# Whole kernel: cross-attention plus ternary FFN block, hand-synchronised on five engines with an eight-step software pipeline over 64 batches

A Trainium2 kernel in raw Bass, reviewed for correctness before it was run.

## The reference

~~~python
import numpy as np
import jax
import jax.numpy as jnp
def _softmax(x, axis=-1):
    return jax.nn.softmax(x, axis=axis)
def _gelu(x):
    return jax.nn.gelu(x, approximate=True)
def _silu(x):
    return jax.nn.silu(x)
def _sigmoid(x):
    return jax.nn.sigmoid(x)
def _layernorm(x, axis=-1, eps=1e-05):
    m = jnp.mean(x, axis=axis, keepdims=True)
    v = jnp.var(x, axis=axis, keepdims=True)
    return (x - m) / jnp.sqrt(v + eps)
def _scatter_add(tgt, idx, src, axis=0):
    return tgt.at[idx].add(src)
def _segment_sum(src, seg, n):
    return jax.ops.segment_sum(src, seg, n)
kernel_name = 'mk_xattn_ffn_d1_seqx_r8_ecbbb5'
def setup_inputs(seed: int=0):
    np.random.seed(seed)
    _w = jnp.asarray
    def _rec_inputs():
        import jax
        import jax.numpy as jnp
        _rk = jax.random.key(seed)
        x = -0.000125 + 0.9999 * jax.random.normal(jax.random.fold_in(_rk, 1), (64, 128, 128), jnp.float32)
        _lenS = 128 - jax.random.randint(jax.random.fold_in(_rk, 7), (64,), 0, max(1, 128 // 4) + 1, jnp.int32)
        _lenS2 = 77 - jax.random.randint(jax.random.fold_in(_rk, 8), (64,), 0, max(1, 77 // 4) + 1, jnp.int32)
        _ctx_768P = jax.random.normal(jax.random.fold_in(_rk, 11), (64, 16, 96), jnp.float32)
        _ctx_768c = jax.random.dirichlet(jax.random.fold_in(_rk, 511), 0.3 * jnp.ones((16,), jnp.float32), (64, 77))
        _ctx_768t = jnp.einsum('bsk,bkd->bsd', _ctx_768c, _ctx_768P)
        _ctx_768t = _ctx_768t * jax.lax.rsqrt(jnp.mean(jnp.square(_ctx_768t)) + 1e-12) * 0.953939
        ctx_768 = 0.00272024 + 0.999456 * (_ctx_768t + 0.3 * jax.random.normal(jax.random.fold_in(_rk, 611), (64, 77, 96), jnp.float32))
        return (x, ctx_768)
    x, ctx_768 = _rec_inputs()
    def _L0_xattn_setup():
        import jax, jax.numpy as jnp
        import numpy as np
        HEADS = 16
        DIM_HEAD = 64
        SCALE = DIM_HEAD ** (-0.5)
        QUERY_DIM = 128
        CONTEXT_DIM = 96
        INNER_DIM = HEADS * DIM_HEAD
        key = jax.random.key(seed)
        ks = jax.random.split(key, 7)
        B, Nq, Nk = (8, 512, 77)
        x = jax.random.normal(ks[0], (B, Nq, QUERY_DIM), dtype=jnp.float32)
        context = jax.random.normal(ks[1], (B, Nk, CONTEXT_DIM), dtype=jnp.float32)
        Wq = jax.random.normal(ks[2], (QUERY_DIM, INNER_DIM), dtype=jnp.float32) * QUERY_DIM ** (-0.5)
        Wk = jax.random.normal(ks[3], (CONTEXT_DIM, INNER_DIM), dtype=jnp.float32) * CONTEXT_DIM ** (-0.5)
        Wv = jax.random.normal(ks[4], (CONTEXT_DIM, INNER_DIM), dtype=jnp.float32) * CONTEXT_DIM ** (-0.5)
        Wo = jax.random.normal(ks[5], (INNER_DIM, QUERY_DIM), dtype=jnp.float32) * INNER_DIM ** (-0.5)
        bo = jnp.zeros((QUERY_DIM,), dtype=jnp.float32)
        return {'x': x, 'context': context, 'Wq': Wq, 'Wk': Wk, 'Wv': Wv, 'Wo': Wo, 'bo': bo}
    _L0_xattn_all = _L0_xattn_setup()
    _L0_xattn_in = {k: v for k, v in _L0_xattn_all.items() if k in ('Wq', 'Wk', 'Wv', 'Wo', 'bo')}
    del _L0_xattn_all
    def _L0_ffn_setup():
        import jax, jax.numpy as jnp
        import numpy as np
        HIDDEN = 128
        INNER = 512
        def _weight_quant(w):
            scale = 1.0 / jnp.clip(jnp.mean(jnp.abs(w)), 1e-05)
            wq = jnp.clip(jnp.round(w * scale), -1.0, 1.0) / scale
            return w + jax.lax.stop_gradient(wq - w)
        def _act_quant(x):
            scale = 127.0 / jnp.clip(jnp.max(jnp.abs(x), axis=-1, keepdims=True), 1e-05)
            xq = jnp.clip(jnp.round(x * scale), -128.0, 127.0) / scale
            return x + jax.lax.stop_gradient(xq - x)
        def _bitlinear(x, w):
            return jnp.einsum('bsi,oi->bso', _act_quant(x), _weight_quant(w))
        key = jax.random.key(seed)
        k0, k1, k2, k3 = jax.random.split(key, 4)
        x = jax.random.normal(k0, (4, 256, HIDDEN), dtype=jnp.float32)
        w_gate = jax.random.normal(k1, (INNER, HIDDEN), dtype=jnp.float32) / np.sqrt(HIDDEN)
        w_up = jax.random.normal(k2, (INNER, HIDDEN), dtype=jnp.float32) / np.sqrt(HIDDEN)
        w_down = jax.random.normal(k3, (HIDDEN, INNER), dtype=jnp.float32) / np.sqrt(INNER)
        return {'x': x, 'w_gate': w_gate, 'w_up': w_up, 'w_down': w_down}
    _L0_ffn_all = _L0_ffn_setup()
    _L0_ffn_in = {k: v for k, v in _L0_ffn_all.items() if k in ('w_gate', 'w_up', 'w_down')}
    del _L0_ffn_all
    return {'x': x, 'ctx_768': ctx_768, 'L0_xattn_Wq': _L0_xattn_in['Wq'], 'L0_xattn_Wk': _L0_xattn_in['Wk'], 'L0_xattn_Wv': _L0_xattn_in['Wv'], 'L0_xattn_Wo': _L0_xattn_in['Wo'], 'L0_xattn_bo': _L0_xattn_in['bo'], 'L0_ffn_w_gate': _L0_ffn_in['w_gate'], 'L0_ffn_w_up': _L0_ffn_in['w_up'], 'L0_ffn_w_down': _L0_ffn_in['w_down']}
def reference(x, ctx_768, L0_xattn_Wq, L0_xattn_Wk, L0_xattn_Wv, L0_xattn_Wo, L0_xattn_bo, L0_ffn_w_gate, L0_ffn_w_up, L0_ffn_w_down):
    import jax
    import jax.numpy as jnp
    def _L0_xattn_ref(x, context, Wq, Wk, Wv, Wo, bo):
        import jax, jax.numpy as jnp
        import numpy as np
        HEADS = 16
        DIM_HEAD = 64
        SCALE = DIM_HEAD ** (-0.5)
        QUERY_DIM = 128
        CONTEXT_DIM = 96
        INNER_DIM = HEADS * DIM_HEAD
        B, Nq, _ = x.shape
        Nk = context.shape[1]
        q = x @ Wq
        k = context @ Wk
        v = context @ Wv
        q = q.reshape(B, Nq, HEADS, DIM_HEAD).transpose(0, 2, 1, 3)
        k = k.reshape(B, Nk, HEADS, DIM_HEAD).transpose(0, 2, 1, 3)
        v = v.reshape(B, Nk, HEADS, DIM_HEAD).transpose(0, 2, 1, 3)
        sim = jnp.einsum('bhid,bhjd->bhij', q, k) * SCALE
        attn = jax.nn.softmax(sim, axis=-1)
        out = jnp.einsum('bhij,bhjd->bhid', attn, v)
        out = out.transpose(0, 2, 1, 3).reshape(B, Nq, INNER_DIM)
        return out @ Wo + bo
    def _L0_ffn_ref(x, w_gate, w_up, w_down):
        import jax, jax.numpy as jnp
        import numpy as np
        HIDDEN = 128
        INNER = 512
        def _weight_quant(w):
            scale = 1.0 / jnp.clip(jnp.mean(jnp.abs(w)), 1e-05)
            wq = jnp.clip(jnp.round(w * scale), -1.0, 1.0) / scale
            return w + jax.lax.stop_gradient(wq - w)
        def _act_quant(x):
            scale = 127.0 / jnp.clip(jnp.max(jnp.abs(x), axis=-1, keepdims=True), 1e-05)
            xq = jnp.clip(jnp.round(x * scale), -128.0, 127.0) / scale
            return x + jax.lax.stop_gradient(xq - x)
        def _bitlinear(x, w):
            return jnp.einsum('bsi,oi->bso', _act_quant(x), _weight_quant(w))
        gate = jax.nn.silu(_bitlinear(x, w_gate))
        up = _bitlinear(x, w_up)
        return _bitlinear(gate * up, w_down)
    x = x + _L0_xattn_ref(_layernorm(x, axis=-1), ctx_768, L0_xattn_Wq, L0_xattn_Wk, L0_xattn_Wv, L0_xattn_Wo, L0_xattn_bo)
    x = x + _L0_ffn_ref(_layernorm(x, axis=-1), L0_ffn_w_gate, L0_ffn_w_up, L0_ffn_w_down)
    return x
_drawn_inputs = setup_inputs
def setup_inputs(seed=0):
    import zlib
    import numpy as np
    out = dict(_drawn_inputs(seed))
    spreads = {'L0_xattn_bo': (0.0, 0.1)}
    factors = {}
    for name, (base, spread) in spreads.items():
        noise = np.random.default_rng([zlib.crc32(name.encode()), seed]).standard_normal(out[name].shape)
        drawn = base * np.exp(spread * noise) if base else spread * noise
        out[name] = jnp.asarray(drawn.astype(out[name].dtype))
    for name, factor in factors.items():
        out[name] = (out[name] * factor).astype(out[name].dtype)
    return out
~~~

## The kernel

A first version; none has passed the check yet.

The kernel folds Wq and Wk into one matrix per head and builds per-group key projections ahead of use. It runs attention, the residual, the second layer norm and the quantised FFN as a pipeline with a lag of four steps. Float32r operands are split into hi and lo halves so that three matmuls come close to fp32, and rounding is done by adding 1.5·2^23. Every hand-over is a counting semaphore; the first and last steps are unrolled and the middle runs in a `Fori` of eight batches per turn.

~~~python
from contextlib import ExitStack
import concourse.bass as bass
from concourse import mybir
F32 = mybir.dt.float32
F32R = mybir.dt.float32r
BF16 = mybir.dt.bfloat16
ALU = mybir.AluOpType
ACT = mybir.ActivationFunctionType
AX = mybir.AxisListType
BATCHES, TOKENS, DIM = 64, 128, 128
KEYS, CTX_DIM = 77, 96
HEADS, HEAD_DIM = 16, 64
HIDDEN = 512
INNER = HEADS * HEAD_DIM
KP = KEYS + 1
KROWS = 96
GROUP = 4
GROUPS = BATCHES // GROUP
UNROLL = 2 * GROUP
LAG = 4
OD = HEAD_DIM + 1
HC = 4
CHUNKS = HEADS // HC
EPS = 1e-5
QMAX = 127.0
TINY = 1e-5
ROUND = 1.5 * 2.0 ** 23
SCALE = HEAD_DIM ** -0.5
S_COLS = (6 * KP, 6 * KP, 4 * KP)
def later(i, n):
    return not isinstance(i, int) or i >= n
def runs(b):
    return not isinstance(b, int) or 0 <= b < BATCHES
def next_group(i):
    return not isinstance(i, int) or i < BATCHES - GROUP
def has_next(i):
    return not isinstance(i, int) or i < BATCHES - 1
def steps(eng, step):
    for i in range(UNROLL):
        step(i, i, i // GROUP, 0)
    with eng.Fori(1, BATCHES // UNROLL - 1) as turn:
        for j in range(UNROLL):
            step(turn * UNROLL + j, j, turn * 2 + j // GROUP, turn)
    for i in range(BATCHES - UNROLL, BATCHES + LAG):
        step(i, i % UNROLL, i // GROUP, i // UNROLL)
def build(nc, x_d, ctx_d, wq_d, wk_d, wv_d, wo_d, bo_d, wf_d, out_d):
    with ExitStack() as stack:
        def sb(name, shape, dt=F32):
            return stack.enter_context(nc.sbuf_tensor(name, shape, dt))
        def bank(name):
            return stack.enter_context(nc.psum_tensor(name, [128, 512], F32))
        def sem(name):
            return stack.enter_context(nc.semaphore(name))
        at_hi = sb("at_hi", [CTX_DIM, HEADS, DIM], F32R)
        at_lo = sb("at_lo", [CTX_DIM, HEADS, DIM], F32R)
        wv_hi = sb("wv_hi", [CTX_DIM, INNER], F32R)
        wv_lo = sb("wv_lo", [CTX_DIM, INNER], F32R)
        wo = sb("wo", [128, INNER // 128, DIM])
        bo = sb("bo", [128, DIM])
        tern = sb("tern", [128, 3, HIDDEN], BF16)
        ident = sb("ident", [128, 128])
        mean_ones = sb("mean_ones", [128, 128])
        minus_half = sb("minus_half", [128, GROUP])
        eps = sb("eps", [128, GROUP])
        wsum = sb("wsum", [128, 3])
        wmean = sb("wmean", [128, 3])
        wscale = sb("wscale", [128, 3])
        wdeq = sb("wdeq", [128, 4])
        x_in = sb("x_in", [128, 2, GROUP, DIM])
        xn = sb("xn", [128, 2, GROUP, DIM])
        xb = sb("xb", [128, 2, GROUP, DIM])
        ctx_in = sb("ctx_in", [CTX_DIM, 2, GROUP, KP])
        ctx_hi = sb("ctx_hi", [CTX_DIM, 2, GROUP, KP], F32R)
        ctx_lo = sb("ctx_lo", [CTX_DIM, 2, GROUP, KP], F32R)
        g_hi = sb("g_hi", [128, 2, GROUP, HEADS * KP], F32R)
        g_lo = sb("g_lo", [128, 2, GROUP, HEADS * KP], F32R)
        out_sb = sb("out_sb", [128, 2, GROUP, DIM])
        bst1 = sb("bst1", [128, 2, GROUP, 6])
        mv1 = sb("mv1", [128, 2, GROUP, 2])
        rstd1 = sb("rstd1", [128, 2, GROUP])
        xt_hi = sb("xt_hi", [128, 2, TOKENS], F32R)
        xt_lo = sb("xt_lo", [128, 2, TOKENS], F32R)
        rowmax = sb("rowmax", [128, 2, HEADS])
        prob = sb("prob", [128, 2, HEADS, KP])
        prob_t = sb("prob_t", [KROWS, HEADS, TOKENS])
        val = sb("val", [KROWS, 2, HEADS, OD])
        orcp = sb("orcp", [128, 2, HEADS])
        o_sb = sb("o_sb", [128, 2, INNER])
        ot_sb = sb("ot_sb", [128, INNER])
        x1 = sb("x1", [128, GROUP, DIM])
        bst2 = sb("bst2", [128, 2, 6])
        mv2 = sb("mv2", [128, 2, 2])
        rstd2 = sb("rstd2", [128, 2])
        x2n = sb("x2n", [128, DIM])
        xmax = sb("xmax", [128, 2])
        xstep = sb("xstep", [128, 2])
        xscale = sb("xscale", [128, 2])
        x2r = sb("x2r", [128, DIM])
        x2t = sb("x2t", [128, TOKENS], BF16)
        fdeq = sb("fdeq", [128, 2, 3])
        hbuf = sb("hbuf", [128, 4, HIDDEN])
        sig, gs, hh, hr = (hbuf[:, n, :] for n in range(4))
        hmax = sb("hmax", [128, 2])
        hstep = sb("hstep", [128, 2])
        hscale = sb("hscale", [128, 2])
        ddeq = sb("ddeq", [128, 2])
        ht = sb("ht", [128, HIDDEN], BF16)
        wq_raw = prob_t[0:HEAD_DIM, :, :]
        wk_raw = o_sb[0:HEAD_DIM, :, :].rearrange("p a n -> p (a n)")[:, 0:HEADS * CTX_DIM]\
            .rearrange("p (h d) -> p h d", h=HEADS)
        wv_raw = ot_sb[0:CTX_DIM, :]
        wf_raw = hbuf[:, 0:3, :]
        score_ps = stack.enter_context(nc.psum_tensor("score_ps", [128, 3, 512], F32))
        copy_ps = [bank("copy_ps0"), bank("copy_ps1")]
        vec_ps = [bank("vec_ps0"), bank("vec_ps1")]
        g_ps = bank("g_ps")
        COPY_USES = ["pt0", "pt1", "pt2", "pt3", "v0", "v1", "ot0", "ot1", "ht", "gate"]
        VEC_USES = ["o0", "o1", "o2", "o3", "x2t", "xnt", "y", "up", "down"]
        def copy_bank(use, j):
            return copy_ps[(COPY_USES.index(use) + j * len(COPY_USES)) % 2]
        def a_bank(c):
            return (copy_ps[0], copy_ps[1], vec_ps[1], g_ps)[c]
        def vec_bank(use, j):
            return vec_ps[(VEC_USES.index(use) + j * len(VEC_USES)) % 2]
        wq_loaded = sem("wq_loaded")
        wk_loaded = sem("wk_loaded")
        wv_loaded = sem("wv_loaded")
        wf_loaded = sem("wf_loaded")
        wo_loaded = sem("wo_loaded")
        bo_loaded = sem("bo_loaded")
        x_loaded = [sem("x_loaded0"), sem("x_loaded1")]
        ctx_loaded = [sem("ctx_loaded0"), sem("ctx_loaded1")]
        out_free = [sem("out_free0"), sem("out_free1")]
        consts = sem("consts")
        ident_ready = sem("ident_ready")
        padded = sem("padded")
        a_ready = sem("a_ready")
        at_hi_done = sem("at_hi_done")
        at_split = sem("at_split")
        wv_hi_done = sem("wv_hi_done")
        wv_split = sem("wv_split")
        wf_summed = sem("wf_summed")
        wmean_ready = sem("wmean_ready")
        wf_step = sem("wf_step")
        tern_ready = sem("tern_ready")
        s_ready = sem("s_ready")
        pt_ready = sem("pt_ready")
        v_ready = sem("v_ready")
        ot_ready = sem("ot_ready")
        ht_ready = sem("ht_ready")
        gate_ready = sem("gate_ready")
        up_ready = sem("up_ready")
        o_ready = sem("o_ready")
        x2t_ready = sem("x2t_ready")
        xnt_ready = sem("xnt_ready")
        y_ready = sem("y_ready")
        down_ready = sem("down_ready")
        g_ready = sem("g_ready")
        pt_copied = sem("pt_copied")
        v_copied = sem("v_copied")
        ot_copied = sem("ot_copied")
        ht_copied = sem("ht_copied")
        gate_exp_done = sem("gate_exp_done")
        h_rounded = sem("h_rounded")
        g_hi_done = sem("g_hi_done")
        exp_done = sem("exp_done")
        max_done = sem("max_done")
        s_shifted = sem("s_shifted")
        den_done = sem("den_done")
        o_scaled = sem("o_scaled")
        g_split = sem("g_split")
        eg1_done = sem("eg1_done")
        sig_done = sem("sig_done")
        gate_used = sem("gate_used")
        up_used = sem("up_used")
        hmax_done = sem("hmax_done")
        hstep_done = sem("hstep_done")
        hscale_done = sem("hscale_done")
        bst2_done = sem("bst2_done")
        mv2_done = sem("mv2_done")
        x2n_done = sem("x2n_done")
        xmax_done = sem("xmax_done")
        xstep_done = sem("xstep_done")
        xscale_done = sem("xscale_done")
        x2r_done = sem("x2r_done")
        x2t_copied = sem("x2t_copied")
        xt_hi_done = sem("xt_hi_done")
        xt_split = sem("xt_split")
        y_added = sem("y_added")
        down_added = sem("down_added")
        ctx_hi_done = sem("ctx_hi_done")
        ctx_split = sem("ctx_split")
        bst_seen = sem("bst_seen")
        bst1_done = sem("bst1_done")
        mv1_done = sem("mv1_done")
        var1_done = sem("var1_done")
        rstd1_done = sem("rstd1_done")
        xc_done = sem("xc_done")
        xn_done = sem("xn_done")
        xb_done = sem("xb_done")
        var2_done = sem("var2_done")
        rstd2_done = sem("rstd2_done")
        fdeq_done = sem("fdeq_done")
        ddeq_done = sem("ddeq_done")
        block = stack.enter_context(nc.Block())
        @block.sync
        def _(sp):
            def load_group(g, p):
                sp.dma_start(x_in[:, p, :, :], x_d[:, bass.ds(g * GROUP, GROUP), :]).then_inc(x_loaded[p], 16)
                sp.dma_start(ctx_in[:, p, :, :], ctx_d[:, bass.ds(g * GROUP, GROUP), :]).then_inc(ctx_loaded[p], 16)
            def load_over(g, p):
                sp.wait_ge(xb_done, g - 1)
                sp.wait_ge(ctx_split, g - 1)
                load_group(g, p)
            def store_group(g, p):
                sp.wait_ge(down_added, g * GROUP + GROUP)
                sp.dma_start(out_d[:, bass.ds(g * GROUP, GROUP), :], out_sb[:, p, :, :]).then_inc(out_free[p], 16)
            for p in range(2):
                sp.sem_inc(out_free[p], 16)
            sp.dma_start(wq_raw, wq_d).then_inc(wq_loaded, 16)
            sp.dma_start(wk_raw, wk_d).then_inc(wk_loaded, 16)
            load_group(0, 0)
            sp.dma_start(wv_raw, wv_d).then_inc(wv_loaded, 16)
            sp.dma_start(bo[:, :], bo_d.broadcast_to([128, DIM])).then_inc(bo_loaded, 16)
            sp.dma_start(wf_raw, wf_d).then_inc(wf_loaded, 16)
            sp.dma_start(wo[:, :, :], wo_d).then_inc(wo_loaded, 16)
            load_group(1, 1)
            load_over(2, 0)
            load_over(3, 1)
            with sp.Fori(2, GROUPS // 2) as pair:
                for p in range(2):
                    load_over(pair * 2 + p, p)
                    store_group(pair * 2 + (p - 4), p)
            for g in range(GROUPS - 4, GROUPS):
                store_group(g, g % 2)
            for p in range(2):
                sp.wait_ge(out_free[p], 16 + 16 * GROUPS // 2)
        @block.gpsimd
        def _(pool):
            pool.memset(ident[:, :], 0.0).then_inc(consts, 1)
            pool.memset(mean_ones[:, :], 1.0 / (DIM * HIDDEN)).then_inc(consts, 1)
            pool.memset(minus_half[:, :], -0.5).then_inc(consts, 1)
            pool.memset(eps[:, :], EPS).then_inc(consts, 1)
            pool.wait_ge(consts, 4)
            pool.affine_select(out=ident[:, :], in_=ident[:, :], compare_op=ALU.not_equal, fill=1.0,
                               base=0, pattern=[[-1, 128]], channel_multiplier=1).then_inc(ident_ready, 1)
            def norm_group(g, p):
                pool.wait_ge(mv1_done, g * GROUP + GROUP)
                pool.tensor_tensor(rstd1[:, p, :], mv1[:, p, :, 1], eps[:, :], ALU.add).then_inc(var1_done, 1)
                pool.wait_ge(var1_done, g + 1)
                pool.tensor_tensor(rstd1[:, p, :], rstd1[:, p, :], minus_half[:, :], ALU.pow)\
                    .then_inc(rstd1_done, 1)
                pool.wait_ge(rstd1_done, g + 1)
                whole = [128, GROUP, DIM]
                pool.tensor_tensor(xn[:, p, :, :], x_in[:, p, :, :], mv1[:, p, :, 0:1].broadcast_to(whole),
                                   ALU.subtract).then_inc(xc_done, 1)
                pool.wait_ge(xc_done, g + 1)
                pool.tensor_tensor(xn[:, p, :, :], xn[:, p, :, :], rstd1[:, p, :].unsqueeze(2).broadcast_to(whole),
                                   ALU.mult).then_inc(xn_done, 1)
            def add_bias(p):
                pool.tensor_tensor(xb[:, p, :, :], x_in[:, p, :, :],
                                   bo[:, :].unsqueeze(1).broadcast_to([128, GROUP, DIM]), ALU.add)\
                    .then_inc(xb_done, 1)
            norm_group(0, 0)
            pool.memset(prob[:, :, :, :], 0.0).then_inc(padded, 1)
            pool.memset(val[:, :, :, :], 0.0).then_inc(padded, 1)
            pool.wait_ge(padded, 2)
            pool.memset(val[:, :, :, HEAD_DIM:OD], 1.0).then_inc(padded, 1)
            pool.wait_ge(a_ready, HEADS // HC)
            pool.memset(prob_t[:, :, :], 0.0).then_inc(padded, 1)
            pool.wait_ge(bo_loaded, 16)
            add_bias(0)
            def step(i, j, g, turn):
                k, p = j % GROUP, (j // GROUP) % 2
                b, q = i - 3, (j - 3) % 2
                if runs(b):
                    pool.wait_ge(mv2_done, b + 1)
                    pool.tensor_tensor(rstd2[:, q:q + 1], mv2[:, q, 1:2], eps[:, 0:1], ALU.add).then_inc(var2_done, 1)
                    pool.wait_ge(var2_done, b + 1)
                    pool.tensor_tensor(rstd2[:, q:q + 1], rstd2[:, q:q + 1], minus_half[:, 0:1], ALU.pow)\
                        .then_inc(rstd2_done, 1)
                if k == 0 and next_group(i):
                    norm_group(g + 1, 1 - p)
                if k == 2 and next_group(i):
                    if later(i, GROUP):
                        pool.wait_ge(y_added, i - 2)
                    add_bias(1 - p)
                if runs(b):
                    pool.wait_ge(xstep_done, b + 1)
                    if later(i, 5):
                        pool.wait_ge(up_used, b - 1)
                    pool.tensor_tensor(fdeq[:, q, :], wdeq[:, 0:3], xstep[:, q:q + 1].broadcast_to([128, 3]), ALU.mult)\
                        .then_inc(fdeq_done, 1)
                b, q = i - 4, j % 2
                if runs(b):
                    pool.wait_ge(hstep_done, b + 1)
                    if later(i, 6):
                        pool.wait_ge(down_added, b - 1)
                    pool.tensor_tensor(ddeq[:, q:q + 1], wdeq[:, 3:4], hstep[:, q:q + 1], ALU.mult)\
                        .then_inc(ddeq_done, 1)
            steps(pool, step)
        @block.scalar
        def _(act):
            for c in range(HEADS // HC):
                act.wait_ge(a_ready, c + 1)
                act.activation(at_hi[:, c * HC:(c + 1) * HC, :], a_bank(c)[0:CTX_DIM, :]
                               .rearrange("p (h d) -> p h d", h=HC), ACT.Copy, scale=SCALE).then_inc(at_hi_done, 1)
            act.wait_ge(wv_loaded, 16)
            act.activation(wv_hi[:, :], wv_raw, ACT.Copy).then_inc(wv_hi_done, 1)
            act.wait_ge(padded, 4)
            def copy_g(n, p, h):
                act.wait_ge(g_ready, n + 1)
                act.activation(g_hi[:, p, :, h * KP:(h + 1) * KP], g_ps[:, 0:GROUP * KP]
                               .rearrange("p (b k) -> p b k", b=GROUP), ACT.Copy).then_inc(g_hi_done, 1)
            for h in range(HEADS):
                copy_g(h, 0, h)
            def step(i, j, g, turn):
                k, p = j % GROUP, (j // GROUP) % 2
                def copy_pt(c):
                    b = i - 1
                    if runs(b):
                        act.wait_ge(pt_ready, b * CHUNKS + c + 1)
                        act.activation(prob_t[0:KP, c * HC:(c + 1) * HC, :], copy_bank(f"pt{c}", j)[0:KP, :]
                                       .rearrange("p (h t) -> p h t", h=HC), ACT.Copy).then_inc(pt_copied, 1)
                def copy_next_g(n):
                    if next_group(i):
                        copy_g(i * GROUP + HEADS + n, 1 - p, k * HC + n)
                def copy_v(n):
                    if runs(i):
                        act.wait_ge(v_ready, i * 2 + n + 1)
                        act.activation(val[0:KP, j % 2, n * 8:(n + 1) * 8, 0:HEAD_DIM], copy_bank(f"v{n}", j)[0:KP, :]
                                       .rearrange("p (h d) -> p h d", d=HEAD_DIM), ACT.Copy).then_inc(v_copied, 1)
                def exp_scores(n, h0, h1):
                    if runs(i):
                        act.wait_ge(s_shifted, i * 2 + n + 1)
                        part = prob[:, j % 2, h0:h1, 0:KEYS]
                        act.activation(part, part, ACT.Exp).then_inc(exp_done, 1)
                copy_pt(0)
                copy_pt(1)
                copy_next_g(0)
                copy_pt(2)
                copy_next_g(1)
                copy_pt(3)
                if runs(i - 4):
                    q = j % 2
                    act.wait_ge(hscale_done, i - 3)
                    act.activation(hr, hh, ACT.Copy, scale=hscale[:, q:q + 1], bias=ROUND).then_inc(h_rounded, 1)
                copy_next_g(2)
                exp_scores(0, 0, 12)
                copy_v(0)
                exp_scores(1, 12, HEADS)
                copy_v(1)
                copy_next_g(3)
                if runs(i - 2):
                    for n in range(2):
                        act.wait_ge(ot_ready, (i - 2) * 2 + n + 1)
                        act.activation(ot_sb[:, n * 512:(n + 1) * 512], copy_bank(f"ot{n}", j)[:, :], ACT.Copy)\
                            .then_inc(ot_copied, 1)
                if runs(i - 4):
                    act.wait_ge(ht_ready, i - 3)
                    act.activation(ht[:, :], copy_bank("ht", j)[:, :], ACT.Copy, bias=-ROUND).then_inc(ht_copied, 1)
                if runs(i - 3):
                    q = (j - 3) % 2
                    act.wait_ge(gate_ready, i - 2)
                    act.wait_ge(fdeq_done, i - 2)
                    act.activation(sig, copy_bank("gate", j)[:, :], ACT.Exp, scale=fdeq[:, q, 0:1])\
                        .then_inc(gate_exp_done, 1)
            steps(act, step)
        @block.vector
        def _(dve):
            def split_ctx(g, p, loads):
                dve.wait_ge(ctx_loaded[p], loads * 16)
                dve.tensor_copy(ctx_hi[:, p, :, :], ctx_in[:, p, :, :]).then_inc(ctx_hi_done, 1)
                dve.wait_ge(ctx_hi_done, g + 1)
                dve.tensor_tensor(ctx_lo[:, p, :, :], ctx_in[:, p, :, :], ctx_hi[:, p, :, :].bitcast(F32),
                                  ALU.subtract).then_inc(ctx_split, 1)
            def stats_group(g, p, loads):
                dve.wait_ge(x_loaded[p], loads * 16)
                for k in range(GROUP):
                    dve.bn_stats(bst1[:, p, k, :], x_in[:, p, k, :]).then_inc(bst1_done, 1)
                dve.wait_ge(bst1_done, g * GROUP + GROUP)
                dve.sem_inc(bst_seen, 1)
                for k in range(GROUP):
                    dve.bn_aggr(mv1[:, p, k, :], bst1[:, p, k, :]).then_inc(mv1_done, 1)
            def split_g(n, p, h):
                dve.wait_ge(g_hi_done, n + 1)
                lo, hi = (t[:, p, :, h * KP:(h + 1) * KP] for t in (g_lo, g_hi))
                dve.tensor_tensor(lo, g_ps[:, 0:GROUP * KP].rearrange("p (b k) -> p b k", b=GROUP),
                                  hi.bitcast(F32), ALU.subtract).then_inc(g_split, 1)
            def split_xt(b, use_bank, q):
                dve.wait_ge(xnt_ready, b + 1)
                dve.tensor_copy(xt_hi[:, q, :], use_bank[:, 0:TOKENS]).then_inc(xt_hi_done, 1)
                dve.wait_ge(xt_hi_done, b + 1)
                dve.tensor_tensor(xt_lo[:, q, :], use_bank[:, 0:TOKENS], xt_hi[:, q, :].bitcast(F32),
                                  ALU.subtract).then_inc(xt_split, 1)
            split_ctx(0, 0, 1)
            stats_group(0, 0, 1)
            for c in range(HEADS // HC):
                dve.wait_ge(at_hi_done, c + 1)
                hs = slice(c * HC, (c + 1) * HC)
                dve.scalar_tensor_tensor(at_lo[:, hs, :], a_bank(c)[0:CTX_DIM, :]
                                         .rearrange("p (h d) -> p h d", h=HC), SCALE,
                                         at_hi[:, hs, :].bitcast(F32), ALU.mult, ALU.subtract).then_inc(at_split, 1)
            dve.wait_ge(wv_hi_done, 1)
            dve.tensor_tensor(wv_lo[:, :], wv_raw, wv_hi[:, :].bitcast(F32), ALU.subtract).then_inc(wv_split, 1)
            split_xt(0, vec_bank("xnt", -1), 0)
            dve.wait_ge(wf_loaded, 16)
            dve.tensor_reduce(out=wsum[:, :], in_=wf_raw, axis=AX.X, op=ALU.add, apply_absolute_value=True)\
                .then_inc(wf_summed, 1)
            for h in range(HEADS):
                split_g(h, 0, h)
            dve.wait_ge(wmean_ready, 1)
            dve.tensor_scalar(wmean[:, :], vec_ps[1][:, 0:3], TINY, None, ALU.max).then_inc(wf_step, 1)
            dve.wait_ge(wf_step, 1)
            dve.reciprocal(wscale[:, :], wmean[:, :]).then_inc(wf_step, 1)
            dve.tensor_scalar(wdeq[:, 0:1], wmean[:, 0:1], -1.0, None, ALU.mult).then_inc(wf_step, 1)
            dve.tensor_copy(wdeq[:, 1:4], wmean[:, :]).then_inc(wf_step, 1)
            dve.wait_ge(wf_step, 4)
            for a in range(3):
                dve.tensor_scalar(wf_raw[:, a, :], wf_raw[:, a, :], wscale[:, a:a + 1], ROUND,
                                  ALU.mult, ALU.add).then_inc(wf_step, 1)
            dve.wait_ge(wf_step, 7)
            dve.tensor_scalar(wf_raw, wf_raw, -ROUND, 1.0, ALU.add, ALU.min).then_inc(wf_step, 1)
            dve.wait_ge(wf_step, 8)
            dve.tensor_scalar(tern[:, :, :], wf_raw, -1.0, None, ALU.max).then_inc(tern_ready, 1)
            def step(i, j, g, turn):
                k, p, q = j % GROUP, (j // GROUP) % 2, j % 2
                def h_sigmoid():
                    dve.wait_ge(gate_exp_done, i - 3)
                    dve.tensor_scalar(sig, sig, 1.0, None, ALU.add).then_inc(eg1_done, 1)
                def h_reciprocal():
                    dve.wait_ge(eg1_done, i - 3)
                    dve.reciprocal(sig, sig).then_inc(sig_done, 1)
                def h_silu():
                    dve.wait_ge(sig_done, i - 3)
                    dve.scalar_tensor_tensor(gs, copy_bank("gate", j - 1)[:, :], fdeq[:, q, 1:2], sig,
                                             ALU.mult, ALU.mult).then_inc(gate_used, 1)
                def h_times_up():
                    dve.wait_ge(gate_used, i - 3)
                    dve.wait_ge(up_ready, i - 3)
                    dve.scalar_tensor_tensor(hh, vec_bank("up", j - 1)[:, :], fdeq[:, q, 2:3], gs,
                                             ALU.mult, ALU.mult).then_inc(up_used, 1)
                def h_max():
                    dve.wait_ge(up_used, i - 3)
                    dve.tensor_reduce(out=hmax[:, q:q + 1], in_=hh, axis=AX.X, op=ALU.max,
                                      apply_absolute_value=True).then_inc(hmax_done, 1)
                def h_step():
                    dve.wait_ge(hmax_done, i - 3)
                    dve.tensor_scalar(hstep[:, q:q + 1], hmax[:, q:q + 1], TINY, 1.0 / QMAX,
                                      ALU.max, ALU.mult).then_inc(hstep_done, 1)
                def h_scale():
                    dve.wait_ge(hstep_done, i - 3)
                    dve.reciprocal(hscale[:, q:q + 1], hstep[:, q:q + 1]).then_inc(hscale_done, 1)
                r = (j - 3) % 2
                def x2_stats():
                    dve.wait_ge(y_added, i - 2)
                    dve.bn_stats(bst2[:, r, :], x1[:, (j - 3) % GROUP, :]).then_inc(bst2_done, 1)
                def x2_mean():
                    dve.wait_ge(bst2_done, i - 2)
                    dve.sem_inc(bst_seen, 1)
                    dve.bn_aggr(mv2[:, r, :], bst2[:, r, :]).then_inc(mv2_done, 1)
                def x2_norm():
                    dve.wait_ge(rstd2_done, i - 2)
                    dve.tensor_scalar(x2n[:, :], x1[:, (j - 3) % GROUP, :], mv2[:, r, 0:1], rstd2[:, r:r + 1],
                                      ALU.subtract, ALU.mult).then_inc(x2n_done, 1)
                def x2_max():
                    dve.wait_ge(x2n_done, i - 2)
                    dve.tensor_reduce(out=xmax[:, r:r + 1], in_=x2n[:, :], axis=AX.X, op=ALU.max,
                                      apply_absolute_value=True).then_inc(xmax_done, 1)
                def x2_step():
                    dve.wait_ge(xmax_done, i - 2)
                    dve.tensor_scalar(xstep[:, r:r + 1], xmax[:, r:r + 1], TINY, 1.0 / QMAX,
                                      ALU.max, ALU.mult).then_inc(xstep_done, 1)
                def x2_scale():
                    dve.wait_ge(xstep_done, i - 2)
                    dve.reciprocal(xscale[:, r:r + 1], xstep[:, r:r + 1]).then_inc(xscale_done, 1)
                def x2_round():
                    dve.wait_ge(xscale_done, i - 2)
                    dve.tensor_scalar(x2r[:, :], x2n[:, :], xscale[:, r:r + 1], ROUND,
                                      ALU.mult, ALU.add).then_inc(x2r_done, 1)
                def s_part(n):
                    if n == 0:
                        ps = score_ps[:, 0:2, 0:6 * KP].rearrange("p c (h k) -> p c h k", k=KP)[:, :, :, 0:KEYS]
                        mx = rowmax[:, q, 0:12].rearrange("p (c h) -> p c h", c=2)
                        pr = prob[:, q, 0:12, 0:KEYS].rearrange("p (c h) k -> p c h k", c=2)
                        return ps, mx, mx.unsqueeze(3).broadcast_to([128, 2, 6, KEYS]), pr
                    ps = score_ps[:, 2, 0:4 * KP].rearrange("p (h k) -> p h k", k=KP)[:, :, 0:KEYS]
                    mx = rowmax[:, q, 12:HEADS]
                    return ps, mx, mx.unsqueeze(2).broadcast_to([128, 4, KEYS]), prob[:, q, 12:HEADS, 0:KEYS]
                def s_max(n):
                    ps, mx, _, _ = s_part(n)
                    dve.wait_ge(s_ready, i * 2 + n + 1)
                    dve.tensor_reduce(out=mx, in_=ps, axis=AX.X, op=ALU.max).then_inc(max_done, 1)
                def s_shift(n):
                    ps, _, mx_b, pr = s_part(n)
                    dve.wait_ge(max_done, i * 2 + n + 1)
                    dve.tensor_tensor(pr, ps, mx_b, ALU.subtract).then_inc(s_shifted, 1)
                def o_den(c):
                    dve.wait_ge(o_ready, (i - 1) * CHUNKS + c + 1)
                    o = vec_bank(f"o{c}", j)[:, 0:HC * OD].rearrange("p (h d) -> p h d", d=OD)
                    dve.reciprocal(orcp[:, (j - 1) % 2, c * HC:(c + 1) * HC], o[:, :, HEAD_DIM]).then_inc(den_done, 1)
                def o_scale(c):
                    o = vec_bank(f"o{c}", j)[:, 0:HC * OD].rearrange("p (h d) -> p h d", d=OD)
                    dve.wait_ge(den_done, (i - 1) * CHUNKS + c + 1)
                    dve.tensor_tensor(o_sb[:, (j - 1) % 2, c * HC * HEAD_DIM:(c + 1) * HC * HEAD_DIM]
                                      .rearrange("p (h d) -> p h d", d=HEAD_DIM), o[:, :, 0:HEAD_DIM],
                                      orcp[:, (j - 1) % 2, c * HC:(c + 1) * HC].unsqueeze(2)
                                      .broadcast_to([128, HC, HEAD_DIM]), ALU.mult).then_inc(o_scaled, 1)
                def split_next_g(n):
                    if next_group(i):
                        split_g(i * GROUP + HEADS + n, 1 - p, k * HC + n)
                hidden, second, scores, values = runs(i - 4), runs(i - 3), runs(i), runs(i - 1)
                if k == 0 and next_group(i):
                    if later(i, 1):
                        dve.wait_ge(v_ready, i * 2)
                    split_ctx(g + 1, 1 - p, turn + j // GROUP + 1)
                if hidden:
                    h_sigmoid()
                if second:
                    x2_stats()
                if hidden:
                    h_reciprocal()
                if second:
                    x2_mean()
                if scores:
                    s_max(0)
                if hidden:
                    h_silu()
                if scores:
                    s_shift(0)
                if hidden:
                    h_times_up()
                if scores:
                    s_max(1)
                if second:
                    x2_norm()
                if scores:
                    s_shift(1)
                if hidden:
                    h_max()
                split_next_g(0)
                if second:
                    x2_max()
                if hidden:
                    h_step()
                if values:
                    o_den(0)
                if hidden:
                    h_scale()
                if values:
                    o_scale(0)
                if second:
                    x2_step()
                split_next_g(1)
                if second:
                    x2_scale()
                if values:
                    o_den(1)
                if second:
                    x2_round()
                if values:
                    o_scale(1)
                split_next_g(2)
                if values:
                    o_den(2)
                if k == 0 and next_group(i):
                    stats_group(g + 1, 1 - p, turn + j // GROUP + 1)
                if values:
                    o_scale(2)
                    o_den(3)
                    o_scale(3)
                split_next_g(3)
                if second:
                    dve.wait_ge(x2t_ready, i - 2)
                    dve.tensor_scalar(x2t[:, :], vec_bank("x2t", j)[:, 0:TOKENS], -ROUND, None, ALU.add)\
                        .then_inc(x2t_copied, 1)
                if has_next(i):
                    split_xt(i + 1, vec_bank("xnt", j), (j + 1) % 2)
                if runs(i - 2):
                    dve.wait_ge(y_ready, i - 1)
                    dve.wait_ge(xb_done, turn * 2 + (j - 2) // GROUP + 1)
                    dve.tensor_tensor(x1[:, (j - 2) % GROUP, :], vec_bank("y", j)[:, 0:DIM],
                                      xb[:, ((j - 2) // GROUP) % 2, (j - 2) % GROUP, :], ALU.add)\
                        .then_inc(y_added, 1)
                if hidden:
                    dve.wait_ge(down_ready, i - 3)
                    dve.wait_ge(ddeq_done, i - 3)
                    if k == 0:
                        dve.wait_ge(out_free[1 - p], (turn + j // GROUP) * 16)
                    dve.scalar_tensor_tensor(out_sb[:, 1 - p, k, :], vec_bank("down", j)[:, 0:DIM], ddeq[:, q:q + 1],
                                             x1[:, k, :], ALU.mult, ALU.add).then_inc(down_added, 1)
            steps(dve, step)
        @block.tensor
        def _(pe):
            pe.wait_ge(wq_loaded, 16)
            pe.wait_ge(wk_loaded, 16)
            for c in range(HEADS // HC):
                for n in range(HC):
                    h = c * HC + n
                    last = pe.matmul(a_bank(c)[0:CTX_DIM, n * DIM:(n + 1) * DIM], wk_raw[:, h, :], wq_raw[:, h, :],
                                     start=True, stop=True)
                last.then_inc(a_ready, 1)
            def transpose_xn(b, p, k, bank_):
                pe.transpose(bank_[:, 0:TOKENS], xn[:, p, k, :], ident[:, :]).then_inc(xnt_ready, 1)
            def make_g(n, p, h):
                if later(n, 1):
                    pe.wait_ge(g_split, n)
                out = g_ps[:, 0:GROUP * KP]
                hi, lo = (t[:, p, :, :].rearrange("p b k -> p (b k)") for t in (ctx_hi, ctx_lo))
                pe.matmul(out, at_hi[:, h, :], hi, start=True, stop=False)
                pe.matmul(out, at_hi[:, h, :], lo, start=False, stop=False)
                pe.matmul(out, at_lo[:, h, :], hi, start=False, stop=True).then_inc(g_ready, 1)
            pe.wait_ge(ident_ready, 1)
            pe.wait_ge(xn_done, 1)
            transpose_xn(0, 0, 0, vec_bank("xnt", -1))
            pe.wait_ge(ctx_split, 1)
            pe.wait_ge(at_split, HEADS // HC)
            for h in range(HEADS):
                make_g(h, 0, h)
            pe.wait_ge(wf_summed, 1)
            pe.matmul(vec_ps[1][:, 0:3], mean_ones[:, :], wsum[:, :], start=True, stop=True).then_inc(wmean_ready, 1)
            pe.wait_ge(wv_split, 1)
            pe.wait_ge(wf_step, 1)
            def step(i, j, g, turn):
                k, p, q = j % GROUP, (j // GROUP) % 2, j % 2
                def copy_free(use):
                    b = i - 1
                    if use in ("pt2", "pt3", "v0", "v1") and runs(b):
                        pe.wait_ge(pt_copied, b * CHUNKS + {"pt2": 1, "pt3": 2, "v0": 3, "v1": 4}[use])
                    elif use in ("ot0", "ot1") and runs(i):
                        pe.wait_ge(v_copied, i * 2 + {"ot0": 1, "ot1": 2}[use])
                    elif use in ("ot0", "ot1") and runs(b):
                        pe.wait_ge(pt_copied, b * CHUNKS + {"ot0": 3, "ot1": 4}[use])
                    elif use in ("ht", "gate") and runs(i - 2):
                        pe.wait_ge(ot_copied, (i - 2) * 2 + {"ht": 1, "gate": 2}[use])
                    elif use in ("pt0", "ot0", "ht") and later(i, 5):
                        pe.wait_ge(ht_copied, i - 4)
                    elif use in ("pt1", "ot1", "gate") and later(i, 4):
                        pe.wait_ge(gate_used, i - 3)
                def transpose_p(c):
                    b = i - 1
                    if runs(b):
                        copy_free(f"pt{c}")
                        pe.wait_ge(exp_done, b * 2 + (1 if c < 3 else 2))
                        for n in range(HC):
                            last = pe.transpose(copy_bank(f"pt{c}", j)[0:KP, n * TOKENS:(n + 1) * TOKENS],
                                                prob[:, (j - 1) % 2, c * HC + n, :], ident[:, :])
                        last.then_inc(pt_ready, 1)
                def values(c):
                    b = i - 1
                    if runs(b):
                        if c >= 2:
                            pe.wait_ge(o_scaled, b * CHUNKS + c - 1)
                        elif c == 0 and later(i, 4):
                            pe.wait_ge(up_used, i - 3)
                        elif c == 0:
                            pe.wait_ge(xt_split, i + 1)
                        elif later(i, 5):
                            pe.wait_ge(down_added, i - 4)
                        elif later(i, 3):
                            pe.wait_ge(y_added, i - 2)
                        elif later(i, 2):
                            pe.wait_ge(o_scaled, (i - 2) * CHUNKS + 3)
                        pe.wait_ge(pt_copied, b * CHUNKS + c + 1)
                        pe.wait_ge(v_copied, b * 2 + (1 if c < 2 else 2))
                        for n in range(HC):
                            h = c * HC + n
                            last = pe.matmul(vec_bank(f"o{c}", j)[:, n * OD:(n + 1) * OD], prob_t[:, h, :],
                                             val[:, (j - 1) % 2, h, :], start=True, stop=True)
                        last.then_inc(o_ready, 1)
                def make_next_g(n):
                    if next_group(i):
                        if n == 0:
                            pe.wait_ge(ctx_split, g + 2)
                        make_g(i * GROUP + HEADS + n, 1 - p, k * HC + n)
                def make_v(n):
                    if runs(i):
                        copy_free(f"v{n}")
                        out = copy_bank(f"v{n}", j)[0:KP, :]
                        hi, lo = (t[:, p, k, :] for t in (ctx_hi, ctx_lo))
                        cols = slice(n * 512, (n + 1) * 512)
                        pe.matmul(out, hi, wv_hi[:, cols], start=True, stop=False)
                        pe.matmul(out, hi, wv_lo[:, cols], start=False, stop=False)
                        pe.matmul(out, lo, wv_hi[:, cols], start=False, stop=True).then_inc(v_ready, 1)
                if runs(i):
                    pe.wait_ge(xt_split, i + 1)
                    pe.wait_ge(g_split, g * HEADS + HEADS)
                    if later(i, 1):
                        pe.wait_ge(s_shifted, i * 2)
                    at = 0
                    for c, cols in enumerate(S_COLS):
                        out = score_ps[:, c, 0:cols]
                        hi, lo = (t[:, p, k, at:at + cols] for t in (g_hi, g_lo))
                        pe.matmul(out, xt_hi[:, q, :], hi, start=True, stop=False)
                        pe.matmul(out, xt_hi[:, q, :], lo, start=False, stop=False)
                        last = pe.matmul(out, xt_lo[:, q, :], hi, start=False, stop=True)
                        if c > 0:
                            last.then_inc(s_ready, 1)
                        at += cols
                transpose_p(0)
                transpose_p(1)
                make_next_g(0)
                values(0)
                transpose_p(2)
                values(1)
                make_next_g(1)
                transpose_p(3)
                values(2)
                make_next_g(2)
                make_v(0)
                values(3)
                make_v(1)
                make_next_g(3)
                if runs(i - 2):
                    pe.wait_ge(o_scaled, (i - 2) * CHUNKS + 4)
                    for n in range(2):
                        copy_free(f"ot{n}")
                        for m in range(4):
                            c = n * 4 + m
                            last = pe.transpose(copy_bank(f"ot{n}", j)[:, m * TOKENS:(m + 1) * TOKENS],
                                                o_sb[:, q, c * 128:(c + 1) * 128], ident[:, :])
                        last.then_inc(ot_ready, 1)
                if runs(i - 3):
                    if runs(i - 1):
                        pe.wait_ge(o_scaled, (i - 1) * CHUNKS + 3)
                    else:
                        pe.wait_ge(up_used, i - 3)
                    pe.wait_ge(x2r_done, i - 2)
                    pe.transpose(vec_bank("x2t", j)[:, 0:TOKENS], x2r[:, :], ident[:, :]).then_inc(x2t_ready, 1)
                if has_next(i):
                    if later(i, 1):
                        pe.wait_ge(o_scaled, (i - 1) * CHUNKS + 4)
                    pe.wait_ge(xn_done, turn * 2 + (j + 1) // GROUP + 1)
                    transpose_xn(i + 1, ((j + 1) // GROUP) % 2, (j + 1) % GROUP, vec_bank("xnt", j))
                if runs(i - 4):
                    copy_free("ht")
                    pe.wait_ge(h_rounded, i - 3)
                    for m in range(4):
                        last = pe.transpose(copy_bank("ht", j)[:, m * TOKENS:(m + 1) * TOKENS],
                                            hr[:, m * 128:(m + 1) * 128], ident[:, :])
                    last.then_inc(ht_ready, 1)
                if runs(i - 2):
                    if runs(i - 3):
                        pe.wait_ge(x2t_copied, i - 2)
                    if not later(i, 3):
                        pe.wait_ge(wo_loaded, 16)
                    pe.wait_ge(ot_copied, (i - 2) * 2 + 2)
                    for c in range(INNER // 128):
                        last = pe.matmul(vec_bank("y", j)[:, 0:DIM], ot_sb[:, c * 128:(c + 1) * 128], wo[:, c, :],
                                         start=(c == 0), stop=(c == INNER // 128 - 1))
                    last.then_inc(y_ready, 1)
                if runs(i - 3):
                    if not later(i, 4):
                        pe.wait_ge(tern_ready, 1)
                    pe.wait_ge(x2t_copied, i - 2)
                    copy_free("gate")
                    pe.matmul(copy_bank("gate", j)[:, :], x2t[:, :], tern[:, 0, :], start=True, stop=True)\
                        .then_inc(gate_ready, 1)
                    if has_next(i):
                        pe.wait_ge(xt_split, i + 2)
                    elif runs(i - 1):
                        pe.wait_ge(o_scaled, (i - 1) * CHUNKS + 4)
                    else:
                        pe.wait_ge(down_added, i - 4)
                    pe.matmul(vec_bank("up", j)[:, :], x2t[:, :], tern[:, 1, :], start=True, stop=True)\
                        .then_inc(up_ready, 1)
                if runs(i - 4):
                    if runs(i - 2):
                        pe.wait_ge(y_added, i - 1)
                    elif runs(i - 3):
                        pe.wait_ge(x2t_copied, i - 2)
                    else:
                        pe.wait_ge(up_used, i - 3)
                    pe.wait_ge(ht_copied, i - 3)
                    for m in range(4):
                        last = pe.matmul(vec_bank("down", j)[:, 0:DIM], ht[:, m * 128:(m + 1) * 128],
                                         tern[:, 2, m * 128:(m + 1) * 128], start=(m == 0), stop=(m == 3))
                    last.then_inc(down_ready, 1)
            steps(pe, step)
def kernel(x, ctx_768, L0_xattn_Wq, L0_xattn_Wk, L0_xattn_Wv, L0_xattn_Wo, L0_xattn_bo,
           L0_ffn_w_gate, L0_ffn_w_up, L0_ffn_w_down):
    import numpy as np
    from concourse import bacc
    from concourse.bass_utils import run_bass_kernel_spmd
    def arr(a):
        return np.asarray(a)
    ctx = np.zeros((CTX_DIM, BATCHES, KP), np.float32)
    ctx[:, :, :KEYS] = arr(ctx_768).transpose(2, 0, 1)
    arrays = {
        "x": arr(x).transpose(1, 0, 2),
        "ctx": ctx,
        "wq": arr(L0_xattn_Wq).reshape(DIM, HEADS, HEAD_DIM).transpose(2, 1, 0),
        "wk": arr(L0_xattn_Wk).reshape(CTX_DIM, HEADS, HEAD_DIM).transpose(2, 1, 0),
        "wv": arr(L0_xattn_Wv),
        "wo": arr(L0_xattn_Wo).reshape(INNER // 128, 128, DIM).transpose(1, 0, 2),
        "bo": arr(L0_xattn_bo).reshape(1, DIM),
        "wf": np.stack([arr(L0_ffn_w_gate).T, arr(L0_ffn_w_up).T,
                        arr(L0_ffn_w_down).T.reshape(HIDDEN // 128, 128, DIM).transpose(1, 0, 2)
                        .reshape(128, HIDDEN)], axis=1),
    }
    arrays = {name: np.ascontiguousarray(a) for name, a in arrays.items()}
    nc = bacc.Bacc("TRN2", target_bir_lowering=False, num_devices=1)
    ins = [nc.dram_tensor(f"{name}_dram", a.shape, F32, kind="ExternalInput").ap() for name, a in arrays.items()]
    out = nc.dram_tensor("out_dram", (128, BATCHES, DIM), F32, kind="ExternalOutput").ap()
    build(nc, *ins, out)
    done = run_bass_kernel_spmd(nc, [{f"{name}_dram": a for name, a in arrays.items()}], core_ids=[0])
    return np.ascontiguousarray(done.results[0]["out_dram"].transpose(1, 0, 2))
~~~

## The check

The check is the build for the chip, then a run in the instruction-level simulator with its race detector on. The run must end, and the outputs must be finite and agree with the reference within bounds. The ways it can end:

A. it passes
B. a data race: two accesses to the same memory (SBUF, PSUM or DRAM) that nothing orders, a PSUM bank conflict among them
C. a semaphore race: a wait that different increments can meet, or an increment or clear that is not ordered with a wait and can change what the wait sees
D. deadlock or hang: instructions wait on each other for ever, whether the build finds the cycle, the simulator stops, or the run times out
E. NaN or inf turns up in an output or on the way
F. wrong values: finite, but they differ from the reference by more than the check allows
G. a read of memory that was never written or still holds another tile's data, or an access out of bounds
H. the build refuses the kernel: no space, an operand or instruction that the hardware rules do not allow, or a check of the builder such as low-precision accumulation
I. the chip stops the program with an error

## The review, before the run

**Space.** PSUM is `score_ps` (3 banks) + 2 + 2 + 1 = 8 banks. SBUF comes to about 191 KB per partition, dominated by `g_hi`/`g_lo` at 39,936 B each, so it fits. There are about 83 semaphores, and no count exceeds 256.

**Copy banks.** `COPY_USES` has ten entries, so parity does not depend on `j`. Bank 0 carries pt0, pt2, v0, ot0, ht; bank 1 carries pt1, pt3, v1, ot1, gate. Each reuse in `copy_free` waits for the previous reader, tail included: at i=65, ot0 takes `ht_copied >= 61` and ot1 takes `gate_used >= 62`.

The thin place is pt0/pt1 at i=1 and i=2, where `copy_free` emits nothing. The bank still holds v0/v1, and `exp_done >= 2b+1` is signalled before `copy_v(0)`. It is closed indirectly. The scores first wait `xt_split >= i+1`. DVE issues that `split_xt` after `split_next_g(3)`, which needs the `copy_next_g(3)` that ACT issues after `copy_v(1)`. This rests on in-order completion on ACT and deserves the least trust.

At i=3 and i=4, the preceding y matmul's `ot_copied` wait covers pt0; at i=4, pt1 waits on `gate_used`.

**Vector banks.** Nine uses alternate with `j`. The chain up→o0 (`up_used`), down→o1 (`down_added`), o0→o2, o1→o3, o2→x2t, o3→xnt, x2t→y, xnt→up, y→down is guarded at each link. Start-up cases i=1..4 and tail cases i=63..67 were checked. `wmean` in `vec_ps[1]` is protected by `pe.wait_ge(wf_step, 1)`.

**Shared PSUM readers.** `g_ps`, the gate bank and the A banks are read by ACT and then DVE, ordered by `g_hi_done`, `gate_exp_done` and `at_hi_done`. The PSUM page's collision rule is respected. Score bank 2 may be written while DVE reads banks 0 and 1.

**Aliased weights.** `prob_t` is cleared only after `a_ready` reaches 4. `o_sb` and `ot_sb` are first reused after A and `wv_split`. `sig` is first written after `tern_ready`, through `gate_ready`.

**Double buffers.**
- `x_in` reload waits `xb_done >= g-1`, which follows the statistics and normalise reads.
- `ctx_hi`/`ctx_lo` overwrite waits `v_ready >= 2i`.
- `xb` reuse waits `y_added >= i-2`, exactly 4g at step 4g+2.
- `fdeq`, `ddeq`, `prob`, `val`, `x1` and `xt_hi` all close through later waits.
- Dependent same-engine operations carry their own waits.

**Output.** `out_free` starts at 16. Group 2 waits for 32, meaning store 0 has landed. Group 15 waits for 128 = 16 + 7·16, and the final wait is 144 = 16 + 8·16. Pre-incrementing a DMA semaphore departs from the DMA page's advice that it be 0 at first use, but the order is fixed on SP.

**Deadlock.** Walking one step, each g split, o scale and copy needs only earlier work on the other engines. Pool blocks in `norm_group` at k=0 until DVE reaches `stats_group`; it has already issued `rstd2`, so DVE gets there. SP's load(4), store(0), load(5) order is ahead of demand: load 5 needs step 10 and is used at step 16.

**Uninitialised reads.** The context pad column is zero from the host. `prob` column 77, `prob_t` rows 78–95 and `val` are cleared. The ones column sums only real probabilities.

**Numerics and layouts.** Weight layouts match the reference. `wdeq` is [-gate, gate, up, down]. ROUND plus an integer is exact in fp32 and in bf16 after subtraction. Rare rounding flips move the output by about 1e-3.

**Build rules.** Float32r extents (78, 312, 468, 512) are even. DVE takes at most one PSUM tensor input per instruction. The remaining doubt is builder acceptance of `pow` on Pool, `Copy` with pointer scale and large bias, and register use in the loops.

Chances: A 58, B 11, C 4, D 6, E 2, F 7, G 2, H 9, I 1.

Forecast: A

## The result

The version passed the check.

## Why

No earlier try and no run with a part left out is shown. The pass says that the program held; the reasons below come from the code.

**Copy banks at the start.** At steps 1 and 2, `copy_free("pt0")` and `copy_free("pt1")` emit no wait, and the banks still hold v0 and v1 of the step before. The transposes' own wait, `exp_done` at `b * 2 + 1`, is met by `exp_scores(0, 0, 12)`, which stands before `copy_v(0)` on the scalar engine. The order comes from elsewhere:
- The scores of step i open with `pe.wait_ge(xt_split, i + 1)`.
- The vector engine issues that `split_xt` after `split_next_g(3)`.
- `split_next_g(3)` waits for the `g_hi_done` of `copy_next_g(3)`, which stands after `copy_v(1)` on the scalar engine.

With `copy_next_g(3)` moved ahead of `copy_v(1)`, the pt1 transposes could overwrite v1 before its copy. With it ahead of both, pt0 would be exposed too (not run).

At step 3 both banks are covered by the y matmul of step 2, which waits for `ot_copied` 2. At step 4, pt0 is covered by `ot_copied` 4 and pt1 by `gate_used` 1. From step 5 the explicit waits apply. So the indirect chain is needed only where `next_group(i)` holds and `split_next_g(3)` really runs.

**Vector banks.** Nine uses per step alternate over two banks, so o0 of step i follows up of step i-1. That up belongs to batch i-4, and `up_used >= i-3` is its exact count. o1 follows down of batch i-5 and waits for `down_added >= i-4`. For o0, a count one lower could let the matmul write a bank that the vector engine is still reading (not run). For o1, the tensor engine has by then passed o0's `up_used >= i-3`, which the vector engine signals after that `down_added`, so this wait is covered twice.

**Output slots.** `out_free` starts at 16. Batch 8, the first of group 2, is written at step 12 and waits for 32, so store 0 has landed. That wait also keeps two stores from being in flight on one semaphore: store 2 needs `down_added` 12, which comes after it. The last wait is 144 = 16 + 8·16.

**Shared hidden buffers.** `hh` is rewritten only after `up_ready`. The tensor engine issues that up matmul after the ht transposes, which wait for `h_rounded`, the scalar engine's read of the old `hh`. `sig` is rewritten after `gate_ready`, behind a tensor-engine wait for `gate_used`.

**Pool against vector.** In a step with k = 0, the pool engine signals `rstd2_done` before `norm_group` waits for `mv1_done`. The vector engine therefore passes `x2_norm` and reaches `stats_group`. With `norm_group` placed first, the pool would wait for statistics that stand behind `x2_norm`, which waits for the pool: a deadlock (not run).

**Padding.** Context column 77 is zero from the host, `prob` column 77 is cleared, and so are `prob_t` rows 78 to 95. The ones column of `val` therefore sums only the 77 real probabilities.

The pass does not show which of these waits are needed, nor how far the outputs lay inside the bounds.

## On a chip

Nothing shown is a run on a chip, so the time taken and the fp32r, `Exp` and pool `pow` results there stay open. The Trainium skill's "PSUM — Partial Sum Buffer" page says that two engines in one bank and quadrant at once raise an error and that colliding data goes wrong, so the bank order argued from the code must also hold under chip timing.

## The review in hindsight

The forecast was right. The deciding step was the one on pt0 and pt1: "It is closed indirectly." The review saw that `copy_free` emits nothing there and that `exp_done` is signalled too early to protect the bank. It then followed `xt_split` through `split_next_g(3)` to a scalar instruction that stands after `copy_v(1)`. Stopping at the missing wait would have given B.

The pool argument, that `rstd2` is issued before the pool blocks in `norm_group`, likewise closed the most plausible deadlock.

Two points are thinner than they read. "Rare rounding flips move the output by about 1e-3" is given without a calculation, and the pass does not report the difference. The output paragraph counts the waits on `out_free` correctly, but does not say why two stores never share the semaphore in flight; the vector engine's wait at k = 0 settles it.

## What to carry to other kernels

When a reuse of a PSUM bank has no wait of its own, follow the other waits that the writer's engine has passed before it, in this step or the one before, back to the reader's engine, and check that the signalling instruction is the read itself, or a compute instruction or a drain that stands after the read. Do this separately for the first and last steps of a pipeline, where some uses are skipped and the previous user of the bank changes. For a DMA semaphore that is shared by two slots or trips and waited for one transfer at a time, check that the earlier transfer has landed before the later one is issued, since the Trainium skill's "DMA: Bandwidth & Descriptors" page says that two in flight on one semaphore can satisfy a wait early.
